# A change to a kernel

A Trainium2 kernel in raw Bass. Each change is traced through the code before it is run; then its result is given, and at the end why.

## The inputs

From the reference program:

~~~python
kernel_name = 'mk_prb_d1_jaxref_r8_866db7'
~~~

The reference program's inputs, by name, type and shape:

~~~text
L0_attn_x: float32 [8, 512, 128]
L0_attn_w_qkv: float32 [128, 3072]
L0_attn_w_out: float32 [1024, 128]
L0_attn_b_out: float32 [128]
L0_attn_logit_scale: float32 [16, 1, 1]
L0_ffn_Wqkv: float32 [6, 128, 3072]
L0_ffn_q_scale: float32 [6, 64]
L0_ffn_k_scale: float32 [6, 64]
L0_ffn_Wo: float32 [6, 1024, 128]
L0_ffn_ln_g: float32 [6, 128]
L0_ffn_ln_b: float32 [6, 128]
L0_ffn_W1: float32 [6, 128, 682]
L0_ffn_b1: float32 [6, 682]
L0_ffn_W2: float32 [6, 341, 128]
L0_ffn_b2: float32 [6, 128]
~~~

## The kernel

This version passes the check below. Parts that the changes do not touch are left out, as marked.

~~~python
from contextlib import ExitStack
import numpy as np
import concourse.bass as bass
from concourse import mybir
P = 128
ALU = mybir.AluOpType
ACT = mybir.ActivationFunctionType
F32 = mybir.dt.float32
I32 = mybir.dt.int32
BF16 = mybir.dt.bfloat16
X = mybir.AxisListType.X
DIM = 128
H, DH = 16, 64
PAIRS = H // 2
INNER = H * DH
WIN = 32
KEYS = 2 * WIN
CST = 3 * 128 + KEYS
SEQ = 512
NU = SEQ // P
NW = P // WIN
QK_SCALE = 8.0
MAX_LOG_SCALE = float(np.log(1.0 / 0.01))
NORM_FLOOR = 1e-24
EPS = 1e-5
FH = int(DIM * 4 * 2 / 3)
CH = [P, P, FH - 2 * P]
NC = len(CH)
ONES_ROW = 96
NEG = -1e30
ROOT_CONSTS = (3.0, 12.0, 768.0)
ROOT_SCALE = 8192.0
RS = 11
RS_POOL = 12
# ... lines 35 to 37 left out
class Turn:
    def __init__(self, l, b, c, v, first=False, last=False):
        self.l, self.b, self.c, self.v, self.first, self.last = l, b, c, v, first, last
# ... lines 41 to 44 left out
    def has(self, k):
        if not self.static:
            return True
        n = self.b * NU + self.c + k
        return (not self.first or n >= 0) and (not self.last or n < NB_ * NU)
# ... lines 50 to 55 left out
    def finishes(self):
        return self.last and not (self.static and self.b < 2)
    def turn_of(self, b, c):
# ... lines 59 to 65 stand in the diff
    assert NB == NB_ and L % 2 == 0
    x_dram = x_in.rearrange("b (k p) d -> p (b k) d", p=P)
    out_dram = out.rearrange("b (k p) d -> b p k d", p=P)
    with ExitStack() as ctx:
        def sb(name, shape, dt=F32):
            return ctx.enter_context(nc.sbuf_tensor(name, shape, dt))
        credits = {}
        def sem(name, credit=0):
            s = ctx.enter_context(nc.semaphore(name))
            credits[name] = (s, credit)
            return s
        def at(name, n):
            return n + credits[name][1]
        x = sb("x", [P, NBLK * DIM])
        acc = sb("acc", [P, NBLK * DIM])
        xnT = sb("xnT", [P, SEQ])
# ... lines 82 to 90 left out
        qT = sb("qT", [P, PAIRS, P])
        kpad = sb("kpad", [P, H, WIN + SEQ])
        es = sb("es", [P, INNER])
        pn = sb("pn", [P, INNER])
        pT = sb("pT", [P, 2, H, WIN])
        y = sb("y", [P, H, P])
        wm = sb("wm", [P, 4 * INNER])
        wv = sb("wv", [P, PAIRS, DIM])
        wo = sb("wo", [P, PAIRS, DIM])
# ... lines 100 to 114 left out
        sc = sb("sc", [P, H])
# ... lines 116 to 119 left out
        av = sb("av", [P, NBLK])
        rstd = sb("rstd", [P, NBLK])
        artmp = sb("artmp", [P, NBLK])
# ... lines 123 to 133 stand in the diff
        xsh = sb("xsh", [P, NU, DIM])
        w1 = sb("w1", [P, 2 * FH])
        w1s = sb("w1s", [P, 2 * FH])
        w2 = sb("w2", [P, NC, DIM])
        sm = sb("sm", [P, 2 + 2 * NC])
        b1s = sb("b1s", [P, 2 * NC])
        fh = sb("fh", [P, NC, SEQ])
        ident = cst[:, 0:P]
        t1 = t12[:, 0:2 * INNER]
        t2 = t12[:, 2 * INNER:4 * INNER]
        wqkL = (wm[:, 0:2 * INNER], acc[:, 0:2 * INNER])
# ... lines 145 to 155 stand in the diff
        fg = qk[:, 0:SEQ]
        fxn = qk[:, 3 * SEQ:4 * SEQ]
        ps = ctx.enter_context(nc.psum_tensor("ps", [P, 8 * 512], F32))
        def bank(n, w=1):
# ... lines 160 to 166 stand in the diff
        s_wq = sem("s_wq")
        s_wvo = sem("s_wvo")
        s_w1 = sem("s_w1")
        s_w2 = sem("s_w2")
        s_xd = sem("s_xd")
        s_accd = sem("s_accd")
        s_accr = sem("s_accr")
        s_wqs = sem("s_wqs")
        s_avg = sem("s_avg")
# ... lines 176 to 178 left out
        s_sc = sem("s_sc")
# ... lines 180 to 190 left out
        a_xcp = sem("a_xcp", 1)
        a_xt = sem("a_xt")
        a_xtsb = sem("a_xtsb")
        a_p = sem("a_p")
        a_qk = sem("a_qk")
        a_sq = sem("a_sq")
        a_ss = sem("a_ss")
        a_fl = sem("a_fl")
        a_gs = sem("a_gs")
        a_rs = sem("a_rs")
        a_sr = sem("a_sr")
        a_kn = sem("a_kn")
        a_dev = sem("a_dev")
        a_tq = sem("a_tq")
        a_qT = sem("a_qT")
        a_tk = sem("a_tk")
# ... lines 207 to 222 stand in the diff
        a_b = sem("a_b")
        a_acc = sem("a_acc")
        l_xs = tuple(sem(f"l_xs{u}") for u in range(NU))
        l_xw = tuple(sem(f"l_xw{u}") for u in range(NU))
# ... lines 227 to 276 left out
        def keys(odd, u):
            rows = slice(odd * DH, (odd + 1) * DH)
            return (kpad[rows].rearrange("p (a s) c -> p a s c", s=2)[:, :, odd, WIN + u * P:WIN + (u + 1) * P],
                    pool2[rows].rearrange("p (h c) -> p h c", h=PAIRS))
        def layers(eng, turn):
            def layer(l, v, first=False, last=False):
# ... lines 283 to 288 left out
                for b in range(NB - 1, NB + 2 if last else NB):
                    for c in range(NU):
                        turn(Turn(l, b, c, v, first, last))
            layer(0, 0, first=True)
            with eng.Fori(0, L // 2 - 1) as pair:
                layer(pair * 2 + 1, 1)
# ... lines 295 to 301 stand in the diff
            with eng.Fori(1, NB - 1) as b:
                attend(b, False, False)
            attend(NB - 1, False, True)
        def past(eng, s, n):
            if not (isinstance(n, int) and n <= 0):
                eng.wait_ge(s, n)
# ... lines 308 to 315 left out
        def heads(ap, n):
            return ap.rearrange("p (h d) -> p h d", h=n)
        def newton(pool, done, count, root, half, tmp, steps=range(RS_POOL), scaled=False):
            for step in steps:
                const = root_const[:, step // 4] if scaled else c15[:, 0:root.shape[-1]]
                to, a, b, op = ((tmp, root, root, ALU.mult), (tmp, tmp, half, ALU.mult),
                                (tmp, const, tmp, ALU.subtract), (root, root, tmp, ALU.mult))[step % 4]
                if step:
                    pool.wait_ge(done, count * RS_POOL + step)
                nc.gpsimd.tensor_tensor(to, a, b, op).then_inc(done, 1)
# ... lines 326 to 341 left out
        def _(sp):
# ... lines 343 to 367 left out
            def store_tokens(b):
                rows = x[:, bass.ds(b * SEQ, SEQ)].rearrange("p (k d) -> p k d", k=NU)
                to = xd[bass.ds(b, 1)].rearrange("a n d -> (a n) d")
                sp.dma_start(to[WIN:WIN + SEQ, 0:DH].rearrange("(k p) d -> p k d", p=P), rows[:, :, 0:DH]).then_inc(s_xd, 16)
                sp.dma_start(to[WIN + 1:WIN + SEQ + 1, DH:DIM].rearrange("(k p) d -> p k d", p=P),
                             rows[:, :, DH:DIM]).then_inc(s_xd, 16)
            sp.dma_start(wqkL[0], a_wqk).then_inc(s_wa, 16)
            sp.dma_start(wv[:].rearrange("p h d -> p (h d)"), a_wv).then_inc(s_wa, 16)
            sp.dma_start(wo[:].rearrange("p h d -> p (h d)"), a_wo).then_inc(s_wa, 16)
            layer_up(0)
            layer_down(0)
            layer_scales(0)
            sp.wait_ge(s_zero, 1)
            for b in range(NB):
# ... lines 382 to 397 stand in the diff
                c, t = s.c, s.t
                if s.turn_of(-1, 2):
                    store_sums(NB - 1)
                    layer_value_output(0)
                    sp.wait_ge(s_accd, 16 * NB)
                if s.has(4):
                    past(sp, l_y, t + 1)
                    rows = xd[bass.ds(s.batch(1), 1)].rearrange("a n d -> (a n) d")
                    sp.dma_start(xs[:, c], rows[WIN + c * P:WIN + (c + 1) * P]).then_inc(l_xs[c], 16)
                if c == 2 and s.ffn(2) and not s.finishes():
                    sp.wait_ge(s_xd, 32 * (2 * NB + s.f2 + 1))
                if s.has(3):
                    u = (c + 3) % NU
                    rows = xd[bass.ds(s.batch(c > 0), 1)].rearrange("a n d -> (a n) d")
# ... lines 412 to 438 left out
                if c == 3 and s.has(0):
                    b = s.batch(0)
                    rows = x[:, bass.ds(b * SEQ, SEQ)].rearrange("p (k d) -> p k d", k=NU)
                    sp.wait_ge(l_x, t + 1)
                    sp.dma_start(xsh[:, :, 0:DH], rows[:, :, 0:DH]).then_inc(f_ld, 16)
                    sp.dma_start(xsh[1:P, :, DH:DIM], rows[0:P - 1, :, DH:DIM]).then_inc(f_ld, 16)
                    sp.dma_start(xsh[0:1, 1:NU, DH:DIM], rows[P - 1:P, 0:NU - 1, DH:DIM]).then_inc(f_ld, 16)
            layers(sp, turn)
            sp.wait_ge(s_out, 16 * NB)
        @block.gpsimd
        def _(pool):
            nc.gpsimd.memset(zero[:], 0.0).then_inc(s_zero, 1)
            nc.gpsimd.memset(c15[:], 1.5).then_inc(s_avg, 1)
# ... lines 452 to 476 stand in the diff
            nc.gpsimd.memset(kpad[:], 0.0).then_inc(s_zero, 1)
            def turn(s):
                c, t = s.c, s.t
                if s.has(1):
                    pool.wait_ge(l_rd, t + 2)
                    past(pool, l_pT, t + 1)
                    nc.gpsimd.tensor_tensor(heads(pn[:], H), heads(es[:], H),
                                            rden[:].unsqueeze(2).to_broadcast([P, H, KEYS]), ALU.mult).then_inc(l_p, 1)
# ... lines 485 to 492 left out
                if c == 0 and s.ffn(1):
# ... lines 494 to 500 left out
                    pool.wait_ge(f_rs, (n + 1) * RS_POOL)
                    nc.gpsimd.tensor_tensor(heads(fnt, NU), heads(fnt, NU), frn[:].unsqueeze(2).to_broadcast([P, NU, DIM]),
                                            ALU.mult).then_inc(f_xn, 1)
            layers(pool, turn)
        @block.scalar
        def _(act):
            act.wait_ge(s_ld, 16 * (4 + NB))
            act.activation(mask[:], cst[:, P:P + KEYS].unsqueeze(1).to_broadcast([P, H // 2, KEYS]),
                           ACT.Copy).then_inc(s_mask, 1)
            act.activation(msel[:].rearrange("p a q -> p (a q)"), cst[:, P + KEYS:CST], ACT.Copy).then_inc(s_mask, 1)
# ... lines 511 to 566 stand in the diff
                return act.activation(y[:].rearrange("p h (w q) -> p w h q", w=NW)[:, 2 * half:2 * half + 2],
                                      src.rearrange("p (w h q) -> p w h q", w=2, h=H), ACT.Copy)
            def gelu(n, c, layer):
# ... lines 570 to 573 left out
                act.activation(fg[0:CH[c], :], bank(7)[0:CH[c], :], ACT.Gelu,
                               bias=b1s[0:CH[c], NC + c:NC + c + 1]).then_inc(f_g, 1)
            def turn(s):
# ... lines 577 to 592 left out
                part = fold_part(s)
# ... lines 594 to 615 left out
                if s.has(2):
                    act.wait_ge(l_sub, t + 3)
                    act.activation(es[:], es[:], ACT.Exp, scale=QK_SCALE).then_inc(l_e, 1)
# ... lines 619 to 621 left out
        def _(dve):
            dve.wait_ge(s_ld, 16 * (4 + NB))
            nc.vector.tensor_scalar(sc[:], sc[:], MAX_LOG_SCALE, None, ALU.min).then_inc(s_sc, 1)
            nc.vector.memset(xsh[0:1, 0, DH:DIM], 0.0).then_inc(f_zero, 1)
# ... lines 626 to 632 stand in the diff
                        dve.wait_ge(a_mvc, at("a_mvc", b))
                    stat = nc.vector.bn_stats(st[:, u], acc[:, bass.ds(b * SEQ + u * P, P)])
                stat.then_inc(a_st, 1)
# ... lines 636 to 640 left out
                dve.wait_ge(a_mv, at("a_mv", b + 1))
                nc.vector.tensor_copy(mv[:, bass.ds(b * NU, NU)], agg[:]).then_inc(a_mvc, 1)
# ... lines 643 to 645 left out
            def normalize_tokens(b):
                tokens = acc[:, bass.ds(b * SEQ, SEQ)]
                dve.wait_ge(a_xcp, at("a_xcp", b))
                past(dve, a_xt, b)
                nc.vector.tensor_tensor(heads(xnn, NU), heads(tokens, NU),
                                        mv[:, bass.ds(b * NU, NU), 0:1].to_broadcast([P, NU, DIM]), ALU.subtract).then_inc(a_dev, 1)
                dve.wait_ge(a_dev, b + 1)
                nc.vector.tensor_tensor(heads(xnn, NU), heads(xnn, NU),
                                        rstd[:, bass.ds(b * NU, NU)].unsqueeze(2).to_broadcast([P, NU, DIM]),
# ... lines 655 to 723 stand in the diff
                dve.wait_ge(s_wqs, (l + 1) * 16)
                nc.vector.tensor_tensor(tabl[:, 0].rearrange("p b c d -> p b (c d)"), tab[:, 0].rearrange("p b c d -> p b (c d)"),
                                        qks[:].rearrange("p c d -> p (c d)").unsqueeze(1).to_broadcast([P, NU, 2 * DH]),
                                        ALU.mult)
                for lo, hi in ((0, DH // 2), (DH // 2, 0)):
# ... lines 729 to 733 left out
            def rotate(i, u, src, done):
                half = slice(i * INNER, (i + 1) * INNER)
# ... lines 736 to 775 left out
            def turn(s):
# ... lines 777 to 823 left out
                if s.has(2):
                    dve.wait_ge(l_s, t + 3)
                    nc.vector.tensor_reduce(mx[:], heads(pool1, H), X, ALU.max).then_inc(l_mx, 1)
                    dve.wait_ge(l_mx, t + 3)
                    past(dve, l_p, t + 2)
                    nc.vector.tensor_tensor(heads(es[:], H), heads(pool1, H),
                                            mx[:].unsqueeze(2).to_broadcast([P, H, KEYS]), ALU.subtract).then_inc(l_sub, 1)
                if s.has(3):
                    dve.wait_ge(l_rs, (t + 4) * RS_POOL)
                    dve.wait_ge(l_rotq, t + 4)
                    dve.wait_ge(l_rotk, t + 4)
                    past(dve, l_tk, t + 3)
# ... lines 836 to 842 stand in the diff
            def fold(n, q):
                pe.wait_ge(s_wvo, (n + 1) * 32)
                for h in range(H):
                    to = slot(h)
                    if to // 4 == q:
                        rows = slice(h % 2 * DH, (h % 2 + 1) * DH)
# ... lines 849 to 860 left out
            pe.wait_ge(s_ld, 16 * (4 + NB))
            pe.wait_ge(s_avg, 1)
            pe.wait_ge(s_mask, 2)
            pe.wait_ge(s_row, 2)
            pe.wait_ge(s_wa, 48)
# ... lines 866 to 970 stand in the diff
                for new in range(2):
                    for w in range(NW):
                        rows = slice(w * WIN, (w + 1) * WIN)
                        m = nc.tensor.matmul(pools[w // 2][:, w % 2 * 512:(w % 2 + 1) * 512], (xs if new else xw)[rows, u],
                                             pT[rows, new].rearrange("p h q -> p (h q)"), start=(new == 0), stop=(new == 1),
                                             skip_group_check=True)
# ... lines 977 to 991 left out
            def ffn_down(n):
                pe.wait_ge(f_h, (n + 1) * NC)
                for k in range(NU):
                    for c in range(NC):
                        rows = P if c < NC - 1 else ONES_ROW + 1
# ... lines 997 to 1123 left out
    first = (row >= WIN)[:, None]
# ... lines 1125 to 1129 left out
    half = np.arange(0, DH, 2, dtype=np.float32)
# ... lines 1131 to 1135 left out
    scale = base[None, :] ** ((t - SEQ // 2) / np.float32(WIN // 2))[:, None]
    scale = np.concatenate([scale, scale], -1)
# ... lines 1138 to 1147 left out
def kernel(**inputs):
# ... lines 1149 to 1151 left out
    x_in = get["L0_attn_x"]
# ... lines 1153 to 1161 left out
    for half in range(2):
        for c in range(NC):
            lo = half * FH + c * P
# ... lines 1165 to 1181 left out
    arrays = {k: np.ascontiguousarray(v) for k, v in arrays.items()}
    nc = bacc.Bacc("TRN2", target_bir_lowering=False, num_devices=1)
    aps = {k: nc.dram_tensor(f"in_{k}", v.shape, F32, kind="ExternalInput").ap() for k, v in arrays.items()}
# ... lines 1185 to 1190 stand in the diff
~~~

## The check

Each version is built for the chip and then run in the instruction-level simulator with its race detector on. The run must end, and the outputs must be finite and agree with the reference within bounds. A version can fail by a data race, a semaphore race, a deadlock, NaN or inf, wrong values, a read of memory that it has not written, or a refusal by the build. The simulator fills memory that was never written with NaN and refuses most reads of bytes that still belong to an earlier tile.

## Change 1, to the kernel above

~~~diff
--- before.py
+++ after.py
@@ -59,7 +59,7 @@
         return self.static and self.b == b and self.c == c
     def batch(self, d):
         return (self.b + d) % NB_ if self.static else self.b + d
-def build(nc, x_in, consts, a_logit, a_bout, a_wqk, a_wv, a_wo, l_wqk, l_wv, l_wo, l_scale, l_w1, l_w2, l_small, out, xd, accd):
+def build(nc, x_in, consts, a_logit, a_bout, a_wqk, a_wv, a_wo, l_wqk, l_wv, l_wo, l_scale, l_w1, l_w2, l_small, out, xd, accd, vd):
     NB = x_in.shape[0]
     L = l_w1.shape[0]
     NBLK = NB * NU
@@ -123,11 +123,9 @@
         ass = sb("ass", [P, NU * 4])
         arn = sb("arn", [P, NU * 4])
         art = sb("art", [P, NU * 4])
-        srn = sb("srn", [P, 2, NU, 2])
         amx = sb("amx", [P, NU, 2])
-        anm = sb("anm", [P, NU, 2])
-        aden = sb("aden", [P, NU, 2])
-        ardn = sb("ardn", [P, NU, 2])
+        aden = sb("aden", [P, 2, NU, 2])
+        ardn = sb("ardn", [P, 2, NU, 2])
         fhalf = sb("fhalf", [P, NU])
         frn = sb("frn", [P, NU])
         frt = sb("frt", [P, NU])
@@ -145,11 +143,15 @@
         mhL = tuple(a[:, 2 * INNER:4 * INNER].rearrange("p (h d) -> p h d", h=H) for a in (wm, acc))
         wqkA = wqkL[0].rearrange("p (a c) -> p a c", a=PAIRS)
         eA = t12[:].rearrange("p (j s k) -> p j s k", j=NU, s=2)
-        pTA = kpad[:].rearrange("p h c -> p (h c)")[:, 0:4 * NU * SEQ].rearrange("p (v s k q) -> p v s k q", v=2, s=2, k=NU)
+        pTA = kpad[:].rearrange("p h c -> p (h c)")[:, 0:4 * NU * SEQ].rearrange("p (v s k q) -> p v s k q", v=2, s=2, k=SEQ // WIN)
         qkA = qn[:].rearrange("p (v u c) -> p v u c", v=2, u=NU)
         qTA, kTA = (qk[:].rearrange("p (i v c) -> p i v c", i=2, v=2)[:, i] for i in range(2))
         sqA = sq[:, 0:INNER]
-        vA = y[:].rearrange("p (v k) d -> p v k d", v=4)
+        vA = qT[:].rearrange("p (v k) d -> p v k d", v=2)
+        ones = pT[:].rearrange("p n h q -> p (n h q)")[:, SEQ:2 * SEQ]
+        rdenA = pT[:].rearrange("p n h q -> p (n h q)")[:, 0:SEQ]
+        rB = pn[:, SEQ:2 * SEQ]
+        vrep = (y[:], wm[:, 2 * INNER:4 * INNER].rearrange("p (k d) -> p k d", k=SEQ // WIN))
         oTA = es[:].rearrange("p (v c) -> p v c", v=2)
         xnn = pn[:, 0:SEQ]
         fnt = xnT[:]
@@ -160,7 +162,8 @@
             return ps[:, 512 * n:512 * (n + w)]
         pool0, pool1, pool2, pool3 = bank(0, 2), bank(2, 2), bank(4, 2), bank(6, 2)
         ps_x = bank(1)
-        ps_pt, ps_y, ps_a, ps_b = bank(4), bank(5), bank(6), bank(7)
+        ps_q, ps_k, ps_v, ps_w = bank(4), bank(5), bank(6), bank(7)
+        ps_heads = bank(4, 4).rearrange("p (g c) -> p g c", g=NW)
         ps_o = ps[:, 0:DIM]
         s_ld = sem("s_ld")
         s_wa = sem("s_wa")
@@ -207,16 +210,16 @@
         a_kT = sem("a_kT")
         a_v = sem("a_v")
         a_vsb = sem("a_vsb")
+        a_vd = tuple(sem(f"a_vd{v}") for v in range(2))
+        a_vr = tuple(sem(f"a_vr{v}") for v in range(2))
         a_s = sem("a_s")
         a_mx = sem("a_mx")
-        a_nm = sem("a_nm")
         a_e = sem("a_e")
         a_rd = sem("a_rd")
-        a_pn = sem("a_pn")
-        a_pt0 = sem("a_pt0")
-        a_pt1 = sem("a_pt1")
-        a_pT0 = sem("a_pT0")
-        a_pT1 = sem("a_pT1")
+        a_rx = sem("a_rx")
+        a_rb = sem("a_rb")
+        a_rB = sem("a_rB")
+        a_T = sem("a_T")
         a_y = sem("a_y")
         a_ysb = sem("a_ysb")
         a_o = sem("a_o")
@@ -295,7 +298,7 @@
                 layer(pair * 2 + 2, 0)
             layer(L - 1, 1, last=True)
         def periods(b, first, last):
-            for a in range(-2 if first else 0, PAIRS + 3 if last else PAIRS):
+            for a in range(-2 if first else 0, PAIRS + 2 if last else PAIRS):
                 yield a, b * PAIRS + a, lambda d, a=a: (not first or a + d >= 0) and (not last or a + d < PAIRS)
         def all_batches(eng, attend):
             attend(0, True, False)
@@ -382,16 +385,32 @@
                 sp.dma_start(xd[b, 0:WIN], zero[:]).then_inc(s_xd, 16)
                 sp.dma_start(xd[b, WIN:WIN + 1, DH:DIM], zero[0:1, DH:DIM]).then_inc(s_xd, 16)
             def store_sums(b):
+                to, rows = accd[:, bass.ds(b * SEQ, SEQ)], acc[:, bass.ds(b * SEQ, SEQ)]
                 sp.wait_ge(a_acc, (b + 1) * PAIRS)
-                sp.dma_start(accd[:, b * SEQ:(b + 1) * SEQ], acc[:, b * SEQ:(b + 1) * SEQ]).then_inc(s_accd, 16)
+                sp.dma_start(to, rows).then_inc(s_accd, 16)
+            def attend(b, first, last):
+                for a, i, has in periods(b, first, last):
+                    v, c = a % 2, b * (PAIRS // 2) + a // 2
+                    if has(0):
+                        sp.wait_ge(a_vd[v], (c + 1) * 16)
+                        past(sp, a_y, i - 1)
+                        for g in range(NW):
+                            sp.dma_start(vrep[v][g * WIN:(g + 1) * WIN],
+                                         vd[a % PAIRS].rearrange("(k p) d -> p k d", p=WIN)).then_inc(a_vr[v], 16)
+                    if has(2):
+                        sp.wait_ge(a_vsb, i + 3)
+                        sp.dma_start(vd[(a + 2) % PAIRS].rearrange("(k p) d -> p k d", p=P), vA[:, v]).then_inc(a_vd[v], 16)
+                    if a == 3 and not first:
+                        store_sums(b - 1)
+                    if a == 6 and not last:
+                        sp.wait_ge(a_xcp, b + 2 + at("a_xcp", 0))
+                        store_tokens(b + 1)
+            sp.wait_ge(a_xcp, at("a_xcp", 1))
+            store_tokens(0)
             for b in range(NB):
-                if b >= 2:
-                    store_sums(b - 2)
-                sp.wait_ge(a_xcp, at("a_xcp", b + 1))
-                store_tokens(b)
+                attend(b, b == 0, b == NB - 1)
             sp.wait_ge(a_p, 2 * NB * PAIRS)
             layer_projection(0, 0)
-            store_sums(NB - 2)
             sp.wait_ge(s_xd, 64 * NB)
             sp.wait_ge(f_zero, 1)
             def turn(s):
@@ -452,25 +471,38 @@
             for k, value in enumerate(ROOT_CONSTS):
                 nc.gpsimd.memset(root_const[:, k], value).then_inc(s_avg, 1)
             nc.gpsimd.memset(floor_const[:], NORM_FLOOR).then_inc(s_avg, 1)
-            pool.wait_ge(s_avg, 2 + len(ROOT_CONSTS))
+            nc.gpsimd.memset(ones, 1.0).then_inc(s_avg, 1)
+            pool.wait_ge(s_avg, 3 + len(ROOT_CONSTS))
             def copy_batch(b):
                 pool.wait_ge(a_xn, b + 1)
                 nc.gpsimd.tensor_copy(x[:, bass.ds(b * SEQ, SEQ)], xnn).then_inc(a_xcp, 1)
             def attend(b, first, last):
                 for a, i, has in periods(b, first, last):
-                    for j in range(NU):
-                        if has(1) and j < 3:
-                            n = i + 1
-                            if j == 0:
-                                pool.wait_ge(a_gs, n + 1)
-                            newton(pool, a_rs, n, arn[:], ass[:], art[:], range(4 * j, 4 * j + 4))
-                        if has(0 if j else -1):
-                            t, v = i * NU + j - 1, (j - 1) % NU
-                            pool.wait_ge(a_rd, t + 1)
-                            nc.gpsimd.tensor_tensor(eA[:, v], eA[:, v], ardn[:, v].unsqueeze(2).to_broadcast([P, 2, SEQ]),
-                                                    ALU.mult).then_inc(a_pn, 1)
-                        if a == 5 and j == 0 and not last:
-                            copy_batch(b + 1)
+                    if has(-1):
+                        n = i - 1
+                        pool.wait_ge(a_rd, n + 1)
+                        past(pool, a_rb, n)
+                        nc.gpsimd.tensor_tensor(heads(rdenA, NU * 2), heads(ones, NU * 2),
+                                                ardn[:, (a - 1) % 2].rearrange("p u h -> p (u h)").unsqueeze(2)
+                                                .to_broadcast([P, NU * 2, DH]), ALU.mult).then_inc(a_rx, 1)
+                    if has(2):
+                        n, v = i + 2, a % 2
+                        c = (a + 2) % PAIRS
+                        pool.wait_ge(a_qk, (n + 1) * 2)
+                        past(pool, a_ss, n)
+                        groups = qkA[:, v].rearrange("p u c -> p (u c)")
+                        nc.gpsimd.tensor_tensor(sqA, groups, groups, ALU.mult).then_inc(a_sq, 1)
+                        pool.wait_ge(a_gs, n + 1)
+                        newton(pool, a_rs, n, arn[:], ass[:], art[:])
+                        root = arn[:].rearrange("p (u c) -> p u c", u=NU)[:, :, 0:2]
+                        pool.wait_ge(a_rs, (n + 1) * RS_POOL)
+                        nc.gpsimd.tensor_tensor(root, root, sc[:, 2 * c:2 * c + 2].unsqueeze(1).to_broadcast([P, NU, 2]),
+                                                ALU.mult).then_inc(a_sr, 1)
+                        pool.wait_ge(a_sr, n + 1)
+                        nc.gpsimd.tensor_tensor(heads(groups, NU * 4), heads(groups, NU * 4),
+                                                arn[:].unsqueeze(2).to_broadcast([P, NU * 4, DH]), ALU.mult).then_inc(a_kn, 1)
+                    if a == 5 and not last:
+                        copy_batch(b + 1)
             copy_batch(0)
             all_batches(pool, attend)
             pool.wait_ge(a_acc, NB * PAIRS)
@@ -511,56 +543,51 @@
             act.wait_ge(s_sc, 1)
             act.activation(sc[:], sc[:], ACT.Exp).then_inc(s_sc, 1)
             act.wait_ge(s_sc, 2)
+            act.activation(sc[:], sc[:], ACT.Copy, scale=-1.0).then_inc(s_sc, 1)
             def copy_tokens(b):
                 act.wait_ge(a_xt, b + 1)
-                act.activation(xnT[:], ps_a, ACT.Copy).then_inc(a_xtsb, 1)
+                act.activation(xnT[:], ps_v, ACT.Copy).then_inc(a_xtsb, 1)
+            def exponentials(a, n, j):
+                t = n * NU + j
+                act.wait_ge(a_mx, t + 1)
+                past(act, a_T, t - 3)
+                for h in range(2):
+                    e = act.activation(eA[:, j, h], bank(j % 2 * 2 + h), ACT.Exp, bias=amx[:, j, h:h + 1], scale=-1.0,
+                                       accum_out=aden[:, a % 2, j, h:h + 1])
+                e.then_inc(a_e, 1)
             def attend(b, first, last):
                 for a, i, has in periods(b, first, last):
-                    for j in range(NU):
-                        if a == 6 and j == 0 and not last:
-                            copy_tokens(b + 1)
-                        if j == 1 and has(1):
-                            act.wait_ge(a_tq, i + 2)
-                            act.activation(qTA[:, (a + 1) % 2], ps_a, ACT.Copy).then_inc(a_qT, 1)
-                        if j == 1 and has(2):
-                            n = i + 2
-                            act.wait_ge(a_p, n * 2 + 1)
-                            past(act, a_tk, n - 1)
-                            act.activation(qkA[:, a % 2, 0:2].rearrange("p u c -> p (u c)"), ps_b, ACT.Copy).then_inc(a_qk, 1)
-                        if j == 3 and has(2):
-                            n = i + 2
-                            act.wait_ge(a_v, n + 1)
-                            past(act, a_y, n - 3)
-                            act.activation(vA[:, (a + 2) % 4].rearrange("p k d -> p (k d)"), ps_b, ACT.Copy).then_inc(a_vsb, 1)
-                        if has(-1 if j < 2 else 0):
-                            n, v = i * NU + j - 2, (j - 2) % NU
-                            p = n // NU if isinstance(n, int) else i - (j < 2)
-                            act.wait_ge(a_pt0, n + 1)
-                            if v == 0:
-                                past(act, a_y, p - 1)
-                            act.activation(pTA[:, (a - (j < 2)) % 2, 0, :, v * P:(v + 1) * P],
-                                           ps_pt.rearrange("p (k q) -> p k q", k=NU), ACT.Copy).then_inc(a_pT0, 1)
-                        if j == 1 and has(2):
-                            n = i + 2
-                            act.wait_ge(a_qk, n * 2 + 1)
-                            past(act, a_ss, n)
-                            act.activation(sqA[:, 0:SEQ], qkA[:, a % 2, 0:2].rearrange("p u c -> p (u c)"),
-                                           ACT.Square).then_inc(a_sq, 1)
-                        if j == 2 and has(2):
-                            n = i + 2
-                            act.wait_ge(a_p, n * 2 + 2)
-                            act.activation(qkA[:, a % 2, 2:4].rearrange("p u c -> p (u c)"), ps_a, ACT.Copy).then_inc(a_qk, 1)
-                            act.wait_ge(a_qk, n * 2 + 2)
-                            act.activation(sqA[:, SEQ:2 * SEQ], qkA[:, a % 2, 2:4].rearrange("p u c -> p (u c)"),
-                                           ACT.Square).then_inc(a_sq, 1)
-                        if has(0):
-                            t = i * NU + j
-                            act.wait_ge(a_nm, t + 1)
-                            past(act, a_pt1, t - 3)
-                            for h in range(2):
-                                e = act.activation(eA[:, j, h], bank(j % 2 * 2 + h), ACT.Exp, bias=anm[:, j, h:h + 1],
-                                                   scale=srn[:, a % 2, j, h:h + 1], accum_out=aden[:, j, h:h + 1])
-                            e.then_inc(a_e, 1)
+                    if has(-1):
+                        exponentials(a - 1, i - 1, 3)
+                    if has(2):
+                        n = i + 2
+                        past(act, a_tk, n - 1)
+                        for half, src in enumerate((ps_q, ps_k)):
+                            act.wait_ge(a_p, n * 2 + half + 1)
+                            act.activation(qkA[:, a % 2, 2 * half:2 * half + 2].rearrange("p u c -> p (u c)"), src,
+                                           ACT.Copy).then_inc(a_qk, 1)
+                    if has(0):
+                        exponentials(a, i, 0)
+                    if has(2):
+                        n = i + 2
+                        act.wait_ge(a_v, n + 1)
+                        past(act, a_vd[a % 2], (b * (PAIRS // 2) + a // 2 + 1) * 16)
+                        act.activation(vA[:, a % 2].rearrange("p k d -> p (k d)"), ps_v, ACT.Copy).then_inc(a_vsb, 1)
+                    if has(-1):
+                        n = i - 1
+                        act.wait_ge(a_rb, n + 1)
+                        past(act, a_ysb, n)
+                        act.activation(rB, ps_w, ACT.Copy).then_inc(a_rB, 1)
+                    if has(1):
+                        act.wait_ge(a_tq, i + 2)
+                        act.activation(qTA[:, (a + 1) % 2], ps_q, ACT.Copy).then_inc(a_qT, 1)
+                        act.wait_ge(a_tk, i + 2)
+                        act.activation(kTA[:, (a + 1) % 2], ps_k, ACT.Copy).then_inc(a_kT, 1)
+                    if a == 5 and not last:
+                        copy_tokens(b + 1)
+                    if has(0):
+                        exponentials(a, i, 1)
+                        exponentials(a, i, 2)
             copy_tokens(0)
             all_batches(act, attend)
             def copy_y(half, src):
@@ -626,7 +653,7 @@
             nc.vector.memset(fh[DH:P, NC - 1], 0.0).then_inc(s_row, 1)
             dve.wait_ge(s_row, 1)
             nc.vector.memset(fh[ONES_ROW:ONES_ROW + 1, NC - 1], 1.0).then_inc(s_row, 1)
-            dve.wait_ge(s_sc, 2)
+            dve.wait_ge(s_sc, 3)
             with dve.Fori(0, NB) as b:
                 for u in range(NU):
                     if u == 0:
@@ -655,69 +682,61 @@
                                         ALU.mult).then_inc(a_xn, 1)
                 nc.vector.tensor_tensor(heads(tokens, NU), heads(tokens, NU), boutb[:].unsqueeze(1).to_broadcast([P, NU, DIM]),
                                         ALU.add).then_inc(a_b, 1)
+            def smallest(n, j):
+                dve.wait_ge(a_s, n * NU + j + 1)
+                nc.vector.tensor_reduce(amx[:, j], bank(j % 2 * 2, 2).rearrange("p (s k) -> p s k", s=2), X,
+                                        ALU.min).then_inc(a_mx, 1)
+            def transpose_weights(a, n, j):
+                dve.wait_ge(a_e, n * NU + j + 1)
+                if j == 0:
+                    past(dve, a_y, n - 1)
+                nc.vector.transpose(pTA[:, a % 2, :, :, j * WIN:(j + 1) * WIN],
+                                    eA[:, j].rearrange("p s (k c) -> p s k c", c=WIN)).then_inc(a_T, 1)
             def attend(b, first, last):
                 for a, i, has in periods(b, first, last):
-                    for j in range(NU):
-                        if j == 0 and has(-3):
-                            n = i - 3
-                            tokens = acc[:, bass.ds((b - (a < 3)) * SEQ, SEQ)]
-                            dve.wait_ge(a_o, n + 1)
-                            if (a - 3) % PAIRS == 0:
-                                dve.wait_ge(a_b, b + (a >= 3))
-                            else:
-                                dve.wait_ge(a_acc, n)
-                            nc.vector.tensor_tensor(tokens, tokens, ps_b, ALU.add).then_inc(a_acc, 1)
-                        if j == 2 and has(-2):
-                            n = i - 2
-                            dve.wait_ge(a_y, n + 1)
-                            past(dve, a_o, n - 1)
-                            nc.vector.tensor_copy(oTA[:, a % 2], ps_y).then_inc(a_ysb, 1)
-                        if has(0 if j else -1):
-                            t, v = i * NU + j - 1, (j - 1) % NU
-                            dve.wait_ge(a_e, t + 1)
-                            nc.vector.reciprocal(ardn[:, v], aden[:, v]).then_inc(a_rd, 1)
-                        if has(0):
-                            t = i * NU + j
-                            dve.wait_ge(a_s, t + 1)
-                            nc.vector.tensor_reduce(amx[:, j], bank(j % 2 * 2, 2).rearrange("p (s k) -> p s k", s=2), X,
-                                                    ALU.max).then_inc(a_mx, 1)
-                            dve.wait_ge(a_mx, t + 1)
-                            if j == 0:
-                                dve.wait_ge(a_sr, i + 1)
-                            nc.vector.scalar_tensor_tensor(out=anm[:, j], in0=amx[:, j], scalar=-1.0, in1=srn[:, a % 2, j],
-                                                           op0=ALU.mult, op1=ALU.mult).then_inc(a_nm, 1)
-                        if j == 3 and has(1):
-                            n = i + 1
-                            dve.wait_ge(a_tk, n + 1)
-                            nc.vector.tensor_copy(kTA[:, (a + 1) % 2], ps_a).then_inc(a_kT, 1)
-                        if has(-1 if j < 2 else 0):
-                            n, v = i * NU + j - 2, (j - 2) % NU
-                            dve.wait_ge(a_pt1, n + 1)
-                            if v == 0:
-                                past(dve, a_y, i - 1)
-                            nc.vector.tensor_copy(pTA[:, (a - (j < 2)) % 2, 1, :, v * P:(v + 1) * P],
-                                                  ps_pt.rearrange("p (k q) -> p k q", k=NU)).then_inc(a_pT1, 1)
-                        if j == 2 and has(1):
-                            n, v = i + 1, (a + 1) % 2
-                            c = (a + 1) % PAIRS
-                            root = arn[:].rearrange("p (u c) -> p u c", u=NU)
-                            dve.wait_ge(a_rs, (n + 1) * RS_POOL)
-                            nc.vector.tensor_tensor(srn[:, v], root[:, :, 0:2], sc[:, 2 * c:2 * c + 2].unsqueeze(1)
-                                                    .to_broadcast([P, NU, 2]), ALU.mult).then_inc(a_sr, 1)
-                            keysA = qkA[:, v, :, P:2 * P].rearrange("p u (h d) -> p u h d", h=2)
-                            nc.vector.tensor_tensor(keysA, keysA, root[:, :, 2:4].unsqueeze(3).to_broadcast([P, NU, 2, DH]),
-                                                    ALU.mult).then_inc(a_kn, 1)
-                        if j == 3 and has(2):
-                            n = i + 2
-                            dve.wait_ge(a_sq, 2 * n + 2)
-                            nc.vector.tensor_reduce(ass[:], heads(sqA, NU * 4), X, ALU.add).then_inc(a_ss, 1)
-                            dve.wait_ge(a_ss, n + 1)
-                            nc.vector.tensor_scalar(ass[:], ass[:], NORM_FLOOR, 0.5, ALU.max, ALU.mult).then_inc(a_fl, 1)
-                            dve.wait_ge(a_fl, n + 1)
-                            nc.vector.tensor_scalar(arn[:].bitcast(I32), ass[:].bitcast(I32), -0.5,
-                                                    float(0x5F3759DF - (1 << 22)), ALU.mult, ALU.add).then_inc(a_gs, 1)
-                        if a == 4 and j == 1 and not last:
-                            normalize_tokens(b + 1)
+                    if has(-2):
+                        n = i - 2
+                        dve.wait_ge(a_y, n + 1)
+                        past(dve, a_o, n - 1)
+                        dve.wait_ge(a_rB, n + 1)
+                        nc.vector.tensor_tensor(oTA[:, a % 2].rearrange("p (j g q) -> p j g q", j=NU, g=NW),
+                                                ps_heads[:, :, 0:P].rearrange("p g (j q) -> p j g q", j=NU),
+                                                rB.rearrange("p (j g q) -> p j g q", j=NU, g=NW), ALU.mult).then_inc(a_ysb, 1)
+                    if has(0):
+                        smallest(i, 0)
+                    if has(-1):
+                        transpose_weights(a - 1, i - 1, 3)
+                        nc.vector.reciprocal(ardn[:, (a - 1) % 2], aden[:, (a - 1) % 2]).then_inc(a_rd, 1)
+                    if has(0):
+                        smallest(i, 1)
+                        transpose_weights(a, i, 0)
+                    if has(-2):
+                        n = i - 2
+                        tokens = acc[:, bass.ds((b - (a < 2)) * SEQ, SEQ)]
+                        dve.wait_ge(a_o, n + 1)
+                        if (a - 2) % PAIRS == 0:
+                            dve.wait_ge(a_b, b + 1)
+                        else:
+                            dve.wait_ge(a_acc, n)
+                        nc.vector.tensor_tensor(tokens, tokens, ps_w, ALU.add).then_inc(a_acc, 1)
+                    if has(2):
+                        n = i + 2
+                        dve.wait_ge(a_sq, n + 1)
+                        past(dve, a_kn, n)
+                        nc.vector.tensor_reduce(ass[:], heads(sqA, NU * 4), X, ALU.add).then_inc(a_ss, 1)
+                        dve.wait_ge(a_ss, n + 1)
+                        nc.vector.tensor_scalar(ass[:], ass[:], NORM_FLOOR, 0.5, ALU.max, ALU.mult).then_inc(a_fl, 1)
+                        dve.wait_ge(a_fl, n + 1)
+                        nc.vector.tensor_scalar(arn[:].bitcast(I32), ass[:].bitcast(I32), -0.5,
+                                                float(0x5F3759DF - (1 << 22)), ALU.mult, ALU.add).then_inc(a_gs, 1)
+                    if has(0):
+                        smallest(i, 2)
+                        transpose_weights(a, i, 1)
+                    if a == 4 and not last:
+                        normalize_tokens(b + 1)
+                    if has(0):
+                        smallest(i, 3)
+                        transpose_weights(a, i, 2)
             normalize_tokens(0)
             all_batches(dve, attend)
             def scale_tables(l):
@@ -836,7 +855,7 @@
                     nc.vector.tensor_tensor(heads(qn[:], 2 * H), heads(t1, 2 * H),
                                             rn[:].unsqueeze(2).to_broadcast([P, 2 * H, DH]), ALU.mult).then_inc(l_qn, 1)
             scale_tables(0)
-            dve.wait_ge(s_avg, 2 + len(ROOT_CONSTS))
+            dve.wait_ge(s_avg, 3 + len(ROOT_CONSTS))
             layers(dve, turn)
         @block.tensor
         def _(pe):
@@ -866,105 +885,104 @@
             def transpose_tokens(b):
                 pe.wait_ge(a_xn, b + 1)
                 for u in range(NU):
-                    t = nc.tensor.transpose(ps_a[:, u * P:(u + 1) * P], xnn[:, u * P:(u + 1) * P], ident)
+                    t = nc.tensor.transpose(ps_v[:, u * P:(u + 1) * P], xnn[:, u * P:(u + 1) * P], ident)
                 t.then_inc(a_xt, 1)
+            def scores(a, i, j):
+                t = i * NU + j
+                if j == 0:
+                    pe.wait_ge(a_qT, i + 1)
+                    pe.wait_ge(a_kT, i + 1)
+                past(pe, a_e, t - 1)
+                for h in range(2):
+                    rows = slice(h * DH, (h + 1) * DH)
+                    m = nc.tensor.matmul(bank(j % 2 * 2 + h), qTA[rows, a % 2, j * P:(j + 1) * P], kTA[rows, a % 2],
+                                         start=True, stop=True)
+                m.then_inc(a_s, 1)
+            def values_times(a, part):
+                for k in range(part * 8, part * 8 + 8):
+                    for h in range(2):
+                        cols = slice(h * DH, (h + 1) * DH)
+                        for g in range(NW):
+                            rows = slice(g * WIN, (g + 1) * WIN)
+                            m = nc.tensor.matmul(ps_heads[cols, g, 0:P], vrep[a % 2][rows, k, cols], pTA[rows, a % 2, h, k],
+                                                 start=(k == 0), stop=(k == SEQ // WIN - 1), skip_group_check=True)
+                return m
             def attend(b, first, last):
                 for a, i, has in periods(b, first, last):
-                    for j in range(NU):
-                        if has(0):
-                            t = i * NU + j
-                            if j == 0:
-                                pe.wait_ge(a_qT, i + 1)
-                                pe.wait_ge(a_kT, i + 1)
-                            past(pe, a_e, t - 1)
-                            for h in range(2):
-                                rows = slice(h * DH, (h + 1) * DH)
-                                m = nc.tensor.matmul(bank(j % 2 * 2 + h), qTA[rows, a % 2, j * P:(j + 1) * P], kTA[rows, a % 2],
-                                                     start=True, stop=True)
-                            m.then_inc(a_s, 1)
-                        if a == 6 and j == 0 and not last:
-                            pe.wait_ge(a_kT, i + 1)
-                            pe.wait_ge(a_vsb, i + 2)
-                            transpose_tokens(b + 1)
-                        if has(-1 if j < 2 else 0):
-                            n, v = i * NU + j - 2, (j - 2) % NU
-                            pe.wait_ge(a_pn, n + 1)
-                            past(pe, a_pT1, n)
-                            for k in range(NU):
-                                m = nc.tensor.transpose(ps_pt[:, k * P:(k + 1) * P], eA[:, v, 0, k * P:(k + 1) * P], ident)
-                            m.then_inc(a_pt0, 1)
-                        if has(-2 if j < 2 else -1):
-                            n, k = i - (2 if j < 2 else 1), (j + 2) % NU
-                            if k == 0:
-                                pe.wait_ge(a_pT0, (n + 1) * NU)
-                                pe.wait_ge(a_pT1, (n + 1) * NU)
-                                pe.wait_ge(a_vsb, n + 1)
-                                past(pe, a_ysb, n)
-                            p = a - (2 if j < 2 else 1)
-                            for h in range(2):
-                                cols = slice(h * DH, (h + 1) * DH)
-                                m = nc.tensor.matmul(ps_y[cols], vA[:, p % 4, k, cols], pTA[:, p % 2, h, k],
-                                                     start=(k == 0), stop=(k == NU - 1), skip_group_check=True)
-                            if k == NU - 1:
-                                m.then_inc(a_y, 1)
-                        if j == 0 and has(1):
-                            n = i + 1
-                            pe.wait_ge(a_qk, (n + 1) * 2)
-                            if has(0):
-                                pe.wait_ge(a_kT, n)
-                            if a == 6 and not last:
-                                pe.wait_ge(a_xtsb, b + 2)
+                    if has(0):
+                        scores(a, i, 0)
+                    if has(2):
+                        n, c = i + 2, (a + 2) % PAIRS
+                        if c == 0:
+                            pe.wait_ge(a_xtsb, b + (1 if first and a < 0 else 2))
+                        past(pe, a_ysb, i - 1)
+                        if not has(0):
+                            past(pe, a_qk, n * 2)
+                        past(pe, a_kT, n - 1)
+                        for u in range(NU):
+                            m = nc.tensor.matmul((ps_q, ps_k)[u // 2][:, u % 2 * 256:(u % 2 + 1) * 256], xnT[:, u * P:(u + 1) * P],
+                                                 wqkA[:, c], start=True, stop=True)
+                            if u % 2 == 1:
+                                m.then_inc(a_p, 1)
+                        past(pe, a_vsb, n)
+                        for u in range(NU):
+                            m = nc.tensor.matmul(ps_v[:, u * P:(u + 1) * P], xnT[:, u * P:(u + 1) * P], wv[:, c],
+                                                 start=True, stop=True)
+                        m.then_inc(a_v, 1)
+                    if has(-1):
+                        n = i - 1
+                        pe.wait_ge(a_rx, n + 1)
+                        past(pe, a_ysb, n)
+                        for j in range(NU):
+                            m = nc.tensor.transpose(ps_w[:, j * P:(j + 1) * P],
+                                                    rdenA[:, j * P:(j + 1) * P], ident)
+                        m.then_inc(a_rb, 1)
+                    if has(0):
+                        scores(a, i, 1)
+                    if has(1):
+                        n = i + 1
+                        pe.wait_ge(a_kn, n + 1)
+                        for part, src, done in ((0, ps_q, a_tq), (1, ps_k, a_tk)):
+                            if has(2):
+                                pe.wait_ge(a_qk, (n + 1) * 2 + part + 1)
+                            else:
+                                past(pe, a_ysb, i - 1)
                             for u in range(NU):
-                                m = nc.tensor.transpose(ps_a[:, u * P:(u + 1) * P], qkA[:, (a + 1) % 2, u, 0:P], ident)
-                            m.then_inc(a_tq, 1)
-                        if j == 2 and has(2):
-                            n, c = i + 2, (a + 2) % PAIRS
-                            pe.wait_ge(a_qk, n * 2 + 1)
-                            for u in range(NU):
-                                m = nc.tensor.matmul(ps_b[:, u * P:(u + 1) * P], xnT[:, u * P:(u + 1) * P], wv[:, c],
-                                                     start=True, stop=True)
-                            m.then_inc(a_v, 1)
-                        if j == 3 and has(1):
-                            n = i + 1
-                            pe.wait_ge(a_kn, n + 1)
-                            if has(2):
-                                pe.wait_ge(a_qk, (n + 2) * 2)
-                            else:
-                                pe.wait_ge(a_qT, n + 1)
-                            for u in range(NU):
-                                m = nc.tensor.transpose(ps_a[:, u * P:(u + 1) * P], qkA[:, (a + 1) % 2, u, P:2 * P], ident)
-                            m.then_inc(a_tk, 1)
-                        if has(-1 if j < 2 else 0):
-                            n, v = i * NU + j - 2, (j - 2) % NU
-                            pe.wait_ge(a_pT0, n + 1)
-                            for k in range(NU):
-                                m = nc.tensor.transpose(ps_pt[:, k * P:(k + 1) * P], eA[:, v, 1, k * P:(k + 1) * P], ident)
-                            m.then_inc(a_pt1, 1)
-                        if j < 2 and has(2):
-                            n, c = i + 2, (a + 2) % PAIRS
-                            if j == 0:
-                                if (a + 2) % PAIRS == 0:
-                                    pe.wait_ge(a_xtsb, b + (1 if first and a < 0 else 2))
-                                past(pe, a_acc, i - 2)
-                                past(pe, a_vsb, n)
-                            elif has(1):
-                                pe.wait_ge(a_qT, n)
-                            for u in range(2):
-                                lo = 2 * j + u
-                                m = nc.tensor.matmul((ps_b, ps_a)[j][:, u * 256:(u + 1) * 256], xnT[:, lo * P:(lo + 1) * P],
-                                                     wqkA[:, c], start=True, stop=True)
-                            m.then_inc(a_p, 1)
-                        if j == 3 and has(-2):
-                            n = i - 2
-                            pe.wait_ge(a_ysb, n + 1)
-                            if has(2):
-                                pe.wait_ge(a_vsb, i + 3)
-                            else:
-                                past(pe, a_acc, n)
-                            for u in range(NU):
-                                m = nc.tensor.matmul(ps_b[:, u * P:(u + 1) * P], oTA[:, a % 2, u * P:(u + 1) * P], wo[:, (a - 2) % PAIRS],
-                                                     start=True, stop=True)
-                            m.then_inc(a_o, 1)
+                                m = nc.tensor.transpose(src[:, u * P:(u + 1) * P], qkA[:, (a + 1) % 2, u, part * P:(part + 1) * P],
+                                                        ident)
+                            m.then_inc(done, 1)
+                    if a == 5 and not last:
+                        pe.wait_ge(a_vsb, i + 3)
+                        transpose_tokens(b + 1)
+                    if has(-2):
+                        n = i - 2
+                        pe.wait_ge(a_ysb, n + 1)
+                        if has(-1):
+                            pe.wait_ge(a_rB, n + 2)
+                        for u in range(NU):
+                            m = nc.tensor.matmul(ps_w[:, u * P:(u + 1) * P], oTA[:, a % 2, u * P:(u + 1) * P], wo[:, (a - 2) % PAIRS],
+                                                 start=True, stop=True)
+                        m.then_inc(a_o, 1)
+                    if has(0):
+                        scores(a, i, 2)
+                    if has(-1):
+                        n, v = i - 1, (a - 1) % 2
+                        pe.wait_ge(a_rB, n + 1)
+                        if has(1):
+                            pe.wait_ge(a_qT, i + 2)
+                            pe.wait_ge(a_kT, i + 2)
+                        if has(2):
+                            pe.wait_ge(a_vsb, i + 3)
+                        if a == 5 and not last:
+                            pe.wait_ge(a_xtsb, b + 2)
+                        past(pe, a_acc, i - 1)
+                        pe.wait_ge(a_T, (n + 1) * NU)
+                        pe.wait_ge(a_vr[v], (b * (PAIRS // 2) + (a + 1) // 2) * 64)
+                        values_times(a - 1, 0)
+                    if has(0):
+                        scores(a, i, 3)
+                    if has(-1):
+                        values_times(a - 1, 1).then_inc(a_y, 1)
             transpose_tokens(0)
             all_batches(pe, attend)
             def windows_times(u, pools):
@@ -1185,6 +1203,7 @@
     out = nc.dram_tensor("out_0_dram", x_in.shape, F32, kind="ExternalOutput").ap()
     xd = nc.dram_tensor("tokens_dram", [x_in.shape[0], WIN + SEQ + WIN, DIM], F32, kind="Internal").ap()
     accd = nc.dram_tensor("sums_dram", [P, x_in.shape[0] * SEQ], F32, kind="Internal").ap()
-    build(nc, out=out, xd=xd, accd=accd, **aps)
+    vd = nc.dram_tensor("values_dram", [PAIRS, SEQ, DIM], F32, kind="Internal").ap()
+    build(nc, out=out, xd=xd, accd=accd, vd=vd, **aps)
     r = run_bass_kernel_spmd(nc, [{f"in_{k}": v for k, v in arrays.items()}], core_ids=[0])
     return r.results[0]["out_0_dram"]
~~~

### Trace

1. The diff, in order.
- `build` gains `vd`.
- `srn` and `anm` go; `aden`, `ardn` get two slots.
- Views change: `pTA` has k=16; `vA` lies on `qT`; `ones` and `rdenA` on `pT`; `rB` on `pn[512:1024]`; `vrep` on `y` and the upper half of `wm`.
- Banks 4-7 become `ps_q, ps_k, ps_v, ps_w`, and `ps_heads` spans all four.
- Semaphores `a_nm, a_pn, a_pt*, a_pT*` go; `a_vd, a_vr, a_rx, a_rb, a_rB, a_T` come.
- `periods` ends at PAIRS+2.
- SP gains `attend`; Pool takes over the squares and scaling; ACT, DVE and PE schedules are rewritten.
- `sc` is negated, and the `s_sc` and `s_avg` thresholds rise by one.
- `vd` is a DRAM tensor.

2. Sizes. `pTA` needs 2·2·16·128 = 8192 of `kpad`'s 16·544 = 8704. `vA` is 2·4·128 = 1024, all of `qT`. `ones` and `rdenA` fill `pT`'s 1024. `vrep[1]` is `wm[2048:4096]`, clear of `wqkA` at 0:2048. `rB` is clear of `xnn` at 0:512. All fit.

3. Mathematics of the signs. `sc` becomes -exp (s_sc 1, 2, 3). Pool multiplies the q roots by it, so scores arrive as -s. `ALU.min` gives -max, and `Exp` with `scale=-1.0, bias=amx` gives exp(s - max). Pool never waits on `s_sc`; is its read ordered? It waits `a_gs`, raised by DVE after `dve.wait_ge(s_sc, 3)`. Ordered.

4. Does the block layout agree? DVE transposes 32x32 blocks only, as the Trainium skill's VectorE page says. Source partition g·32+q, column k·32+c goes to partition g·32+c, `[k, j*32+q]`. `vrep` partition g·32+p, index k holds token k·32+p, for every g. The matmul over rows of g contracts 32 keys of block k, and 16 k cover 512. Its columns are (j,q), going to bank 4+g. `oTA` is read back as (j g q), which is query j·128+g·32+q. `rdenA` transposed puts 1/den of head h on partitions h·64..h·64+63 in the same query order. Values agree.

5. PSUM collision: each row tile g writes only bank 4+g, so no two row tiles of this loop share a bank, which the Trainium skill's PSUM page requires. `start` at k=0 clears quadrants 0-1 for h=0 and 2-3 for h=1, separately. Bits survive the gap between part 0 and part 1, since scores(3) uses banks 2-3.

6. Value path by SP. Pair n is stored in period a=n-2 after `a_vsb` >= n+1. Replicas in period a=n wait `a_vd[v]` >= (c+1)·16: for n=0, 16; n=1, 16 on v=1; n=2, 32; for b=1, a=0, 80 after four earlier stores plus this one. Four DMAs raise `a_vr[v]` by 64. PE at a=1 waits (0+1)·64 on v=0; at a=2, 1·64 on v=1; at a=0, b=1, 4·64 on v=1, for pair 7. At a=9 has(-1) is false. Counts match, and the full total is awaited.

7. Reuse on this path. `vrep[v]` is overwritten after `past(sp, a_y, i-1)`, so heads i-2 are done. `vA[a%2]` is overwritten by ACT after `a_vd` for pair i. `vd` slot reuse lies eight pairs back, whose `a_vr` PE had awaited before the `a_y` that SP awaited. Closed.

8. Banks 4-5 in PE. Period a: projection i+2 waits `a_ysb` >= i-1 and `a_kT` >= i+1, with `a_qT` >= i+1 from scores(0). Prologue a=-1: `past(pe, a_qk, 2)` guards pair 0's copy. The q/k transposes for i+1 wait `a_qk` >= (n+1)·2+part+1, at a=-1 3 then 4. Heads wait `a_qT`, `a_kT` >= i+2. In the tail a=6 uses `a_ysb` and a=7 relies on out(5), which waits `a_ysb` >= 6. Closed.

9. Banks 6-7. `ps_v`: `past(pe, a_vsb, n)`, token transposes at a=5 wait `a_vsb` i+3, heads wait `a_xtsb` b+2. `ps_w`: reciprocal transposes, ACT copy (`a_rB`), out (`a_rB` n+2 = i), DVE add (`a_acc` >= i-1), heads. Each owner is awaited. At a=9 has(-1) is false; out(7) needs only `a_ysb` 8.

10. Buffers of the softmax. `eA[:, j]` is rewritten after `a_T` >= t-3, which is exactly transpose t-4. `pTA[v]` is rewritten after `a_y` >= n-1. `aden` slot n%2 is rewritten by exp(n+2,0), behind `a_mx` raised after DVE's reciprocal of n. `ardn` is rewritten after DVE's `a_rB` wait, which implies pair i-2's Pool read. `rdenA` has `past(pool, a_rb, n)`. `rB` has `past(act, a_ysb, n)`.

11. Pool chain. `sqA` waits `a_ss`; DVE waits `a_sq` n+1 and `a_kn` n before touching `ass` and `arn`. Newton makes 12 increments; the root product waits (n+1)·12, the in-place scaling waits `a_sr`. Its overwrite of `groups` follows the square through `a_gs`. `s_avg`: 1+3+1+1 = 6 = 3+3.

12. Deadlock? Middle period: DVE ysb(i-2) needs heads and `rB` of the last period; PE S0, projections; ACT exp(i-1,3), qk; DVE T(i-1,3), reciprocal; Pool rx; PE rb, S1; DVE min1; ACT exp(i,0), v, rB, qT/kT; PE out; DVE T(i,0), acc; PE S2, heads, S3. Pool's kn for i+1 belongs to the previous period. At a=4 DVE normalizes, at a=5 Pool copies and PE transposes after tk, ACT copies after kT. SP at a=3 waits `a_acc` 8b, met at a=1; at a=6 it waits b+3, met by Pool at a=5. No cycle appears.

13. DVE output: `acc` batch b-(a<2), `a_b` >= b+1 at a=2, right. `oTA` waits `a_o` >= i-3. PE reads and ACT reads of reused buffers in later layers follow the `a_acc` chain; several layer lines are left out.

14. Legality: GpSimd touches only SBUF; the DVE product has one PSUM input. The Trainium skill does not say whether the builder takes a transpose over `[P, 2, 16, 32]`. The riskiest access is heads writing banks 4-7 over four other owners, closed by the waits of steps 8 and 9. The forecast is a pass.

Verdict before the run: it passes the check (chance of passing: 80 in 100).

### Result

The version passed the check. It also gave the right result on a Trainium2 chip.

## Why change 1 passed

A near version failed with a data race:

~~~text
PsumBankConflict: PSUM bank conflict (core 0): Activation READ(ps) and the earlier PE WRITE(ps) both use PSUM bank 4, partitions 0-31, and nothing orders them: the earlier instruction is PE instruction #14 and engine Activation is only synchronized with PE instructions through #6.
Prior Instruction I-13602 :  PE Matmult out=[dt.float32@ps_set+2304:[[4096, 128], [1, 256]]] in=[dt.float32@wm_set+256:[[4096, 128], [1, 256]], dt.float32@xnT_set+128:[[512, 128], [1, 128]]] start_tensor_calc=True stop_tensor_calc=True tile_size=(128, 128) tile_position=(0, 0)  update:S[a_p]++1
[cut]
~~~

From that version to this one:

~~~diff
--- before.py
+++ after.py
@@ -917,4 +917,6 @@
                             pe.wait_ge(a_xtsb, b + (1 if first and a < 0 else 2))
                         past(pe, a_ysb, i - 1)
+                        if not has(0):
+                            past(pe, a_qk, n * 2)
                         past(pe, a_kT, n - 1)
                         for u in range(NU):
~~~

The riskiest place is the shared use of banks 4 and 5 while the pipeline fills.

In a middle period, the projection of pair i+2 is safe. In the period before, the q/k transposes waited `pe.wait_ge(a_qk, (n + 1) * 2 + part + 1)`, so ACT's copies of pair i+1 out of `ps_q` and `ps_k` were already awaited.

At a = -2, `has(1)` is false and no such transposes run. At a = -1, they stand after the projection. There `past(pe, a_ysb, i - 1)` and `past(pe, a_kT, n - 1)` get -2 and 0, so neither waits. `scores(a, i, 0)` is skipped as well. Only `if not has(0): past(pe, a_qk, n * 2)` is left: with n = 1 it waits for 2, both copies of pair 0.

The near version lacks exactly those two lines. Its message names a PE write at `ps_set+2304`, which is bank 4, column 256, with weights at `wm_set+256` and tokens at `xnT_set+128`: pair 1, u = 1. The unordered ACT read is likely the copy of pair 0 from `ps_q`.

The PSUM page gives the rule: two engines on one bank and quadrant need an order. The message confirms it.

The trace in hindsight. Step 8 decided it: "`past(pe, a_qk, 2)` guards pair 0's copy" is the wait whose absence the near run exposes, and its counts 3 then 4 for the a = -1 transposes recount correctly. The result settles step 14's doubt: the build took the DVE transpose over `[P, 2, 16, 32]`, and the results were right in both the simulator and the chip run. Step 13 rested on left-out layer lines for reuse in later layers, and the pass found no fault there. Step 12's "No cycle appears" is borne out by the run ending.

To carry over. When a software pipeline is rescheduled over shared PSUM banks, check the prologue trips separately: a wait that a later stage supplies in steady state may be absent or placed too late while the pipeline fills.
